# A change to a kernel

A Trainium2 kernel in Tile. Each change is traced through the code before it is run; then its result is given, and at the end why.

## The inputs

From the reference program:

~~~python
kernel_name = 'mk_seq_preln_d2_jaxref_r4_c1d18b'
~~~

The reference program's inputs, by name, type and shape:

~~~text
L0_attn_x: float32 [4, 1024, 256]
L0_attn_w_attn: float32 [256, 768]
L0_attn_b_attn: float32 [768]
L0_attn_w_proj: float32 [256, 256]
L0_attn_b_proj: float32 [256]
L0_ffn_router_w: float32 [256, 4]
L0_ffn_router_b: float32 [4]
L0_ffn_wq: float32 [4, 256, 256]
L0_ffn_bq: float32 [4, 256]
L0_ffn_wk: float32 [4, 256, 256]
L0_ffn_bk: float32 [4, 256]
L0_ffn_wv: float32 [4, 256, 256]
L0_ffn_bv: float32 [4, 256]
L0_ffn_wo: float32 [4, 256, 256]
L0_ffn_bo: float32 [4, 256]
L1_attn_Wq: float32 [256, 256]
L1_attn_Wk: float32 [256, 256]
L1_attn_Wv: float32 [256, 256]
L1_attn_Wo: float32 [256, 256]
L1_ffn_gate_w: float32 [256, 64]
L1_ffn_shared_gate_w: float32 [256, 1]
L1_ffn_shared_gate_up_w: float32 [256, 1024]
L1_ffn_shared_down_w: float32 [512, 256]
L1_ffn_expert_gate_up_w: float32 [64, 256, 256]
L1_ffn_expert_down_w: float32 [64, 128, 256]
~~~

## The kernel

This version passes the check below. Parts that the changes do not touch are left out, as marked.

~~~python
from contextlib import ExitStack
import numpy as np
import concourse.bass as bass
import concourse.tile as tile
from concourse import mybir
from concourse.masks import make_identity
from concourse._compat import with_exitstack
F32 = mybir.dt.float32
BF16 = mybir.dt.bfloat16
U32 = mybir.dt.uint32
I32 = mybir.dt.int32
AF = mybir.ActivationFunctionType
ALU = mybir.AluOpType
AX = mybir.AxisListType
PSUM = bass.MemoryType.PSUM
DRAM = bass.MemoryType.DRAM
P = 128
B, T, C = 4, 1024, 256
H, HD = 16, 16
VW = HD + 1
NG = 4
NT = T // P
NTOK = B * T
E0 = 4
E1, TOPK, CAP = 64, 8, 128
I1, IS = 128, 512
EPS = 1e-5
NEG = -1.0e12
ROW_BIAS = 16
ROW_MAX = 17
GAP = 4
XW = C + E1
NROW = NTOK + CAP
def interleave(a, b):
    streams = [s for s in (a, b) if s is not None]
    while streams:
        for s in list(streams):
            try:
                next(s)
            except StopIteration:
                streams.remove(s)
class Kernel:
    def __init__(self, ctx, tc, ins, out):
        self.tc, self.nc, self.ins, self.out = tc, tc.nc, ins, out
        nc = self.nc
        self.const = ctx.enter_context(tc.tile_pool(name="const", bufs=1))
        self.xpool = ctx.enter_context(tc.tile_pool(name="x", bufs=1))
        self.npool = ctx.enter_context(tc.tile_pool(name="xnT", bufs=2))
        self.small = ctx.enter_context(tc.tile_pool(name="small", bufs=2))
        self.lnp = ctx.enter_context(tc.tile_pool(name="ln", bufs=3))
        self.x = []
        self.xnT_of = {}
        for b in range(B):
            t = self.xpool.tile([P, NT, C], F32, tag=f"x{b}", name=f"x{b}")
# ... lines 55 to 57 left out
        self.ident = self.const.tile([P, P], F32, tag="ident", name="ident")
        make_identity(nc, self.ident)
        self.ones = self.const.tile([1, P], F32, tag="ones", name="ones")
        nc.gpsimd.memset(self.ones, 1.0)
    def layernorm(self, b, ps, rows=None, pool=None):
        for _ in self.norm(b, ps, rows, pool):
            pass
        return self.xnT_of[b]
    def norm(self, b, ps, rows=None, pool=None):
        nc = self.nc
        x = self.x[b]
        mv = self.small.tile([P, NT, 2], F32, tag="mv", name="mv")
        for i in range(NT):
            st = self.small.tile([P, 6], F32, tag="st", name="st")
            nc.vector.bn_stats(st, x[:, i, :])
            nc.vector.bn_aggr(mv[:, i, :], st)
        rstd = self.small.tile([P, NT], F32, tag="rstd", name="rstd")
# ... lines 75 to 77 left out
        shift = self.small.tile([P, NT], F32, tag="shift", name="shift")
        nc.vector.scalar_tensor_tensor(shift, mv[:, :, 0], -1.0, rstd, ALU.mult, ALU.mult)
        xnT = (pool or self.npool).tile([P, 2, T], F32, tag="xnT", name="xnT")
        for h in range(2):
            pt = ps.tile([P, 2, 4, P], F32, tag="s", name="pt")
            for q in range(4):
                i = 4 * h + q
                if rows is None:
                    xn = self.lnp.tile([P, C], F32, tag="xn", name="xn")
# ... lines 87 to 99 left out
    def open_attention(self, ctx):
        tc, nc = self.tc, self.nc
        self.ps = ctx.enter_context(tc.tile_pool(name="ps", bufs=2, space=PSUM))
        self.ps_m = ctx.enter_context(tc.tile_pool(name="ps_m", bufs=3, space=PSUM))
        self.ps_av = ctx.enter_context(tc.tile_pool(name="ps_av", bufs=1, space=PSUM))
        self.qk = ctx.enter_context(tc.tile_pool(name="qk", bufs=3))
        self.pp = ctx.enter_context(tc.tile_pool(name="pp", bufs=6))
        self.p2 = ctx.enter_context(tc.tile_pool(name="p2", bufs=2))
        held = ctx.enter_context(tc.tile_pool(name="held", bufs=1))
        self.v_buf, self.mx_buf = [], []
        for k in range(2):
            v = held.tile([P, NT, H * VW + 32 - VW], F32, tag=f"v{k}", name=f"v{k}")
            nc.gpsimd.memset(v, 1.0)
            self.v_buf.append(v)
            m = held.tile([P, 4, 4, 32], F32, tag=f"mx{k}", name=f"mx{k}")
# ... lines 115 to 117 left out
        self.ident_b = held.tile([P, P], BF16, tag="ident_b", name="ident_b")
        nc.vector.tensor_copy(self.ident_b, self.ident)
        self.mask_qk = held.tile([P, P], BF16, tag="mask_qk", name="mask_qk")
        self.mask_kq = held.tile([P, P], BF16, tag="mask_kq", name="mask_kq")
# ... lines 122 to 127 left out
    def next_v(self):
        self.n_v += 1
        return self.v_buf[self.n_v % 2]
    def project(self, w, g, xnT, name, n=NT):
        nc = self.nc
        pt = self.ps.tile([P, 2, 512], F32, tag="s", name=name)
        for h in range((n + 3) // 4):
            wd = min(512, n * P - h * 512)
            for c in range(2):
                nc.tensor.matmul(
                    pt[:, h, 0:wd],
                    lhsT=w[:, c, g * P : (g + 1) * P],
                    rhs=xnT[:, c, h * 512 : h * 512 + wd],
                    start=(c == 0),
                    stop=(c == 1),
                )
        return pt.rearrange("p h t -> p (h t)")[:, 0 : n * P]
    def project_v(self, w, xnT, v, n=NT):
        nc = self.nc
        for h in range((n + 3) // 4):
            m = min(4, n - 4 * h)
            pt = self.ps.tile([P, 4, C], F32, tag="s", name="pv")
# ... lines 150 to 164 left out
    def out_bias(self, pool, tag, bv, bo, wo):
        nc = self.nc
        col = self.p2.tile([P, 2], F32, tag="bcol", name="bcol")
        nc.sync.dma_start(out=col, in_=bv.rearrange("o (c p) -> p (o c)", p=P))
        rep = self.p2.tile([P, 2, P], F32, tag="brep", name="brep", bufs=1)
        nc.vector.tensor_copy(rep, col.unsqueeze(2).to_broadcast([P, 2, P]))
        row = self.p2.tile([P, C], F32, tag="brow", name="brow", bufs=1)
        nc.sync.dma_start(out=row, in_=bo.to_broadcast([P, C]))
        pb = self.ps_m.tile([P, 512], F32, tag="t", name="pbias")
        for c in range(2):
            nc.tensor.matmul(
                pb[:, 0:C], lhsT=rep[:, c, :], rhs=wo[:, c, :], start=(c == 0), stop=(c == 1)
            )
        out = pool.tile([P, C], F32, tag=tag, name="bias")
        nc.vector.tensor_tensor(out, pb[:, 0:C], row, ALU.add)
        return out
    def add_bias(self, b, bias):
        x = self.x[b]
        self.nc.gpsimd.tensor_tensor(x, x, bias.unsqueeze(1).to_broadcast([P, NT, C]), ALU.add)
    def units_of(self, job, causal):
        n = job["n"]
        first = n if n <= 4 else (n + 1) // 2
        halves = [(0, first * P)] + ([(first * P, (n - first) * P)] if n > first else [])
        units = []
# ... lines 189 to 202 left out
    def both(self, a, b, causal):
        nc = self.nc
        masks, after = [], []
        if a is not None:
# ... lines 207 to 213 left out
            s = self.ps.tile([P, 2, 512], F32, tag="s", name="s1")
# ... lines 215 to 229 left out
        if b is not None:
# ... lines 231 to 235 left out
            e = self.pp.tile([P, 2, 512], F32, tag="e", name="e")
            u["es"].setdefault(kt, {})[pair] = e, q0
            for jj in range(2):
                r = 32 * (2 * pair + jj)
                t = self.ps_m.tile([P, 512], F32, tag="t", name="s2")
# ... lines 241 to 254 left out
        for at, mask in masks:
# ... lines 256 to 258 left out
    def set_max(self, u):
# ... lines 260 to 268 left out
        pm = self.ps_m.tile([P, 512], F32, tag="t", name="pm")
# ... lines 270 to 276 left out
    def times_v(self, u, kt, half):
        nc = self.nc
        if kt == 0 and half == 0:
            u["av"] = self.ps_av.tile([P, 512], F32, tag="av", name="av")
        pairs = u["es"][kt] if half == 0 else u["es"].pop(kt)
        v = u["job"]["v"]
        end = u["nq"] * P
        for j in range(4):
            e, q0 = pairs[j // 2]
            mid = q0 + (end - q0 + P) // (2 * P) * P
            c0, c1 = (q0, mid) if half == 0 else (mid, end)
            if c0 == c1:
                continue
            c = (4 * u["g"] + j) * VW
            nc.tensor.matmul(
                u["av"][32 * j : 32 * j + 32, c0:c1],
                lhsT=v[:, kt, c : c + 32],
                rhs=e[:, j % 2, c0 - q0 : c1 - q0],
                start=(kt == 0 and half == 0),
                stop=(kt == u["n_kt"] - 1),
                skip_group_check=True,
            )
    def divide(self, u):
        nc = self.nc
        g, nq, i0 = u["g"], u["nq"], u["q0"] // P
        avs = self.p2.tile([P, 512], F32, tag="avs", name="avs")
        nc.scalar.copy(avs[:, 0 : nq * P], u["av"][:, 0 : nq * P])
        yield
        pt = self.ps_m.tile([P, 4, 4, 32], F32, tag="t", name="py")
        for q in range(nq):
            nc.tensor.transpose(
                pt[:, q].rearrange("p h r -> p (h r)"), avs[:, q * P : (q + 1) * P], self.ident
            )
        rec = self.p2.tile([P, 4, 4], F32, tag="rec", name="rec")
        nc.vector.reciprocal(rec[:, 0:nq], pt[:, 0:nq, :, HD])
        nc.vector.tensor_tensor(
            u["job"]["y"][:, i0 : i0 + nq, 64 * g : 64 * (g + 1)].rearrange(
                "p q (h d) -> p q h d", d=HD
            ),
            pt[:, 0:nq, :, 0:HD],
            rec[:, 0:nq].unsqueeze(3).to_broadcast([P, nq, 4, HD]),
            ALU.mult,
        )
        yield
    def project_out(self, y, wo, give, n=NT):
        nc = self.nc
        yield
        for h in range((n + 3) // 4):
            m = min(4, n - 4 * h)
            pt = self.ps.tile([P, 4, 2, P], F32, tag="s", name="pyT")
            for q in range(m):
                for c in range(2):
                    nc.tensor.transpose(
                        pt[:, q, c, :], y[:, 4 * h + q, c * P : (c + 1) * P], self.ident
                    )
            yT = self.pp.tile([P, 4, 2, P], F32, tag="e", name="yT")
            nc.scalar.copy(yT[:, 0:m], pt[:, 0:m])
            yield
            po = self.ps.tile([P, 4, C], F32, tag="s", name="po")
            for q in range(m):
                for c in range(2):
                    nc.tensor.matmul(
                        po[:, q, :], lhsT=yT[:, q, c, :], rhs=wo[:, c, :],
                        start=(c == 0), stop=(c == 1),
                    )
            give(4 * h, m, po[:, 0:m])
            yield
    def add_to_x(self, b):
        def give(i, m, po):
            xs = self.x[b][:, i : i + m, :]
            self.nc.vector.tensor_tensor(xs, po, xs, ALU.add)
        return give
    def run_attention(self, jobs, causal):
        with self.tc.manual_schedule(engines={mybir.EngineType.PE}):
            self._run_attention(jobs, causal)
    def _run_attention(self, jobs, causal):
        units = [u for job in jobs for u in self.units_of(job, causal)]
        ahead, behind, starts = [], [], {}
        for u in units:
            u["first"] = len(ahead)
            ahead += [(u, s, k == len(u["max"]) - 1) for k, s in enumerate(u["max"])]
            behind += [(u, s, k == len(u["exp"]) - 1) for k, s in enumerate(u["exp"])]
        unit = max(len(u["max"]) for u in units)
        lead = unit + min(GAP, unit)
        if len(units) == NG:
            lead = min(lead, 2 * unit - 1)
        running = []
        def begin(name, u, parts, now=False):
            if now:
                next(parts)
            running.append(parts)
            u[name] = parts
        def settle(parts):
            for _ in parts:
                pass
            if parts in running:
                running.remove(parts)
        def prepare(u):
            job = u["job"]
            job["y"] = self.p2.tile([P, NT, C], F32, tag="y", name="y", bufs=1)
            yield from job["prepare"](job)
        def make_qk(u):
            yield from u["job"]["make_qk"](u["job"], u["g"])
        def values(u):
            yield from u["job"]["values"](u["job"])
        held = []
        for u in units:
            if u["k"]:
                continue
            if u["g"] == 0:
                starts.setdefault(max(0, u["first"] - 24), []).append(("prepare", u, prepare))
            at = max(0, u["first"] - 6)
            if held[2:]:
                at = max(at, min(u["first"], held[-3] + lead))
            starts.setdefault(at, []).append(("make", u, make_qk))
            held.append(u["first"] + sum(len(o["max"]) for o in units if o["job"] is u["job"] and o["g"] == u["g"]))
        late = []
        for tick in range(len(ahead) + lead + 4):
            for name, u, f in starts.pop(tick, ()):
                begin(name, u, f(u))
            a = ahead[tick] if tick < len(ahead) else None
            b = behind[tick - lead] if 0 <= tick - lead < len(behind) else None
            if a is not None and "mx" not in a[0]:
                u = a[0]
                if u["k"] == 0:
                    if u["g"] == 0:
                        settle(u["prepare"])
                        begin("valued", u["job"], values(u))
                    settle(u["make"])
                u["qk"] = u["job"]["qk", u["g"]]
                u["mx"] = self.p2.tile([P, 4, 4, 2], F32, tag="mx", name="mx")
            if b is not None and b[1][0] == 0:
                settle(b[0]["set_max"])
            self.both(a and a[:2], b and b[:2], causal)
            if a is not None and a[2]:
                begin("set_max", a[0], self.set_max(a[0]), True)
            while late and late[0][0] <= tick:
                _, u, kt, half = late.pop(0)
                if (u["g"], u["k"], kt, half) == (0, 0, 0, 0):
                    settle(u["job"]["valued"])
                self.times_v(u, kt, half)
                if kt == u["n_kt"] - 1 and half == 1:
                    begin("divide", u, self.divide(u), True)
                    if u["g"] == NG - 1 and u["last"]:
                        begin("finish", u, u["job"]["finish"](u["job"]))
            if b is not None and len(b[0]["es"][b[1][0]]) == 2:
                late += [(tick + 2 + h, b[0], b[1][0], h) for h in range(2)]
            if running:
                parts = running[0]
                if next(parts, self) is self:
                    running.pop(0)
                else:
                    running.append(running.pop(0))
        assert not late
        while running:
            settle(running[0])
    def load_w(self, pool, name, src, width):
        t = pool.tile([P, 2, width], F32, tag=name, name=name)
        self.nc.sync.dma_start(out=t, in_=src.rearrange("(c p) n -> p c n", p=P))
        return t
    def load_row(self, pool, name, src):
        t = pool.tile([1, C], F32, tag=name, name=name)
        self.nc.sync.dma_start(out=t, in_=src)
        return t
    def layer0_attn(self):
        tc, nc, ins = self.tc, self.nc, self.ins
        wp, rp = self.w1, self.r1
        wq = self.load_w(wp, "wq", ins["a_wq"], 512)
        wk = self.load_w(wp, "wk", ins["a_wk"], 512)
        wv = self.load_w(wp, "wv", ins["a_wv"], C)
        wo = self.load_w(wp, "wo", ins["a_wo"], C)
        bq = rp.tile([P, NG], F32, tag="a_bq", name="bq")
        bk = rp.tile([P, NG], F32, tag="a_bk", name="bk")
        nc.sync.dma_start(out=bq, in_=ins["a_bq"])
        nc.sync.dma_start(out=bk, in_=ins["a_bk"])
        nc.vector.tensor_scalar(bq, bq, 0.25, None, ALU.mult)
        bias = self.out_bias(rp, "a_bias", ins["a_bv"], ins["a_bo"], wo)
        kc = self.p2.tile([P, T], F32, tag="kc", name="kc")
        nc.sync.dma_start(out=kc, in_=ins["pos_rows"])
        self.ffn_constants()
        jobs = []
        for b in range(B):
            def prepare(job, b=b):
                yield from self.norm(b, self.ps)
                job["xnT"] = self.xnT_of[b]
                self.add_bias(b, bias)
            def values(job):
                job["v"] = self.next_v()
                yield from self.project_v(wv, job["xnT"], job["v"])
            def make_qk(job, g):
                qa = self.qk.tile([P, T], F32, tag="qa", name="qa")
                ka = self.qk.tile([P, T], F32, tag="ka", name="ka")
                job["qk", g] = qa, ka
                pq = self.project(wq, g, job["xnT"], "pq")
                nc.scalar.activation(
                    qa, pq, AF.Identity, bias=bq[:, g : g + 1], scale=0.25
                )
                yield
                pk = self.project(wk, g, job["xnT"], "pk")
                nc.vector.scalar_tensor_tensor(
                    ka, pk, bk[:, g : g + 1], kc, ALU.add, ALU.add
                )
                yield
            def finish(job, b=b):
                yield from self.project_out(job["y"], wo, self.add_to_x(b))
                yield from self.route0(b)
            jobs.append(dict(n=NT, prepare=prepare, make_qk=make_qk, values=values, finish=finish))
        self.run_attention(jobs, causal=True)
    def open_ffn(self, ctx):
        tc = self.tc
        self.r1 = ctx.enter_context(tc.tile_pool(name="r1", bufs=1))
        self.rows = ctx.enter_context(tc.tile_pool(name="rows", bufs=2))
        self.w1 = ctx.enter_context(tc.tile_pool(name="w1", bufs=2))
        dram = ctx.enter_context(tc.tile_pool(name="d1", bufs=1, space=DRAM))
        self.xc = [dram.tile([E0 * T, C], F32, tag=f"xc{b}", name=f"xc{b}") for b in range(B)]
        self.routed = {}
    def ffn_constants(self):
        nc, ins, rp = self.nc, self.ins, self.r1
        self.rw = rp.tile([P, 2, E0], F32, tag="rw", name="rw")
        nc.sync.dma_start(out=self.rw, in_=ins["r_w"].rearrange("(c p) e -> p c e", p=P))
        self.rb = rp.tile([1, E0], F32, tag="rb", name="rb")
        nc.sync.dma_start(out=self.rb, in_=ins["r_b"])
        self.f_bq = rp.tile([P, E0, NG], F32, tag="bq", name="bq")
        self.f_bk = rp.tile([P, E0, NG], F32, tag="bk", name="bk")
        nc.sync.dma_start(out=self.f_bq, in_=ins["f_bq"])
        nc.sync.dma_start(out=self.f_bk, in_=ins["f_bk"])
        nc.vector.tensor_scalar(self.f_bq, self.f_bq, 0.5, None, ALU.mult)
        zeros = rp.tile([P, C], F32, tag="zeros", name="zeros")
        nc.gpsimd.memset(zeros, 0.0)
        for b in range(B):
            nc.sync.dma_start(
                out=self.xc[b].rearrange("(i p) c -> p i c", p=P),
                in_=zeros.unsqueeze(1).to_broadcast([P, E0 * NT, C]),
            )
        self.before = rp.tile([P, P], F32, tag="before", name="before")
        nc.gpsimd.memset(self.before, 1.0)
        nc.gpsimd.affine_select(
            self.before, self.before, pattern=[[1, P]], compare_op=ALU.is_gt, fill=0.0, base=0,
            channel_multiplier=-1,
        )
        self.allones = rp.tile([P, P], F32, tag="allones", name="allones")
        nc.gpsimd.memset(self.allones, 1.0)
        self.place = rp.tile([P, T], F32, tag="place", name="place")
        nc.gpsimd.iota(
            self.place, pattern=[[1, T]], base=0, channel_multiplier=0,
            allow_small_or_imprecise_dtypes=True,
        )
        self.base = rp.tile([P, E0], F32, tag="base", name="base")
        nc.gpsimd.iota(
            self.base, pattern=[[T, E0]], base=0, channel_multiplier=0,
            allow_small_or_imprecise_dtypes=True,
        )
        self.tiles = rp.tile([1, NT], F32, tag="tiles", name="tiles")
        nc.gpsimd.iota(
            self.tiles, pattern=[[P, NT]], base=0, channel_multiplier=0,
            allow_small_or_imprecise_dtypes=True,
        )
        self.neg = rp.tile([P, 1], F32, tag="neg", name="neg")
        nc.sync.dma_start(out=self.neg, in_=ins["neg_rows"])
    def route0(self, b):
        nc, rp, sm = self.nc, self.r1, self.small
        rows = self.rows.tile([P, NT, C], F32, tag="rows", name="rows")
        yield from self.norm(b, self.ps, rows)
        xnT = self.xnT_of[b]
        yield
        pl = self.ps_m.tile([P, 512], F32, tag="t", name="pl")
        lg = pl[:, 0 : NT * E0].rearrange("p (i e) -> p i e", e=E0)
        for i in range(NT):
            for c in range(2):
                nc.tensor.matmul(
                    lg[:, i, :], lhsT=xnT[:, c, i * P : (i + 1) * P], rhs=self.rw[:, c, :],
                    start=(c == 0), stop=False,
                )
            nc.tensor.matmul(lg[:, i, :], lhsT=self.ones, rhs=self.rb, start=False, stop=True)
        pr = sm.tile([P, NT, E0], F32, tag="pr", name="pr")
        self.softmax(pr, lg, E0)
        rank = sm.tile([P, NT, E0], F32, tag="rank", name="rank")
        nc.vector.memset(rank, 0.0)
        cmp = sm.tile([P, NT], F32, tag="cmp", name="cmp")
        for e in range(E0):
            for o in range(E0):
                if o == e:
                    continue
                nc.vector.tensor_tensor(
                    cmp, pr[:, :, o], pr[:, :, e], ALU.is_ge if o < e else ALU.is_gt
                )
                nc.vector.tensor_tensor(rank[:, :, e], rank[:, :, e], cmp, ALU.add)
        mem = sm.tile([P, NT, E0], F32, tag="mem", name="mem")
        nc.vector.tensor_scalar(mem, rank, 1.5, None, ALU.is_lt)
        counts = sm.tile([P, NT + 1, E0], F32, tag="counts", name="counts")
        nc.gpsimd.memset(counts[:, 0, :], 0.0)
        for i in range(NT):
            nc.gpsimd.tensor_tensor(counts[:, i + 1, :], counts[:, i, :], mem[:, i, :], ALU.add)
        yield
        yield
        pc = self.ps_m.tile([P, 512], F32, tag="t", name="pc")
        nb = NT * E0
        nc.tensor.matmul(
            pc[:, 0:nb], lhsT=self.before, rhs=mem.rearrange("p i e -> p (i e)"),
            start=True, stop=False,
        )
        nc.tensor.matmul(
            pc[:, 0:nb], lhsT=self.allones, rhs=counts[:, 0:NT, :].rearrange("p i e -> p (i e)"),
            start=False, stop=True,
        )
        nc.tensor.matmul(
            pc[:, nb : nb + E0], lhsT=self.allones, rhs=counts[:, NT, :], start=True, stop=True
        )
        cnt = rp.tile([P, E0], F32, tag=f"cnt{b}", name="cnt")
        nc.vector.tensor_copy(cnt, pc[:, nb : nb + E0])
        more = sm.tile([1, E0, NT], F32, tag="more", name="more")
        nc.vector.tensor_tensor(
            more, cnt[0:1, :].unsqueeze(2).to_broadcast([1, E0, NT]),
            self.tiles.unsqueeze(1).to_broadcast([1, E0, NT]), ALU.is_gt,
        )
        nf = sm.tile([1, E0], F32, tag="nf", name="nf")
        nc.vector.tensor_reduce(nf, more, AX.X, ALU.add)
        n_tiles = rp.tile([1, E0], I32, tag=f"n{b}", name="n")
        nc.vector.tensor_copy(n_tiles, nf)
        at = sm.tile([P, NT, E0], F32, tag="at", name="at")
        nc.vector.tensor_tensor(
            at, pc[:, 0:nb].rearrange("p (i e) -> p i e", e=E0),
            self.base.unsqueeze(1).to_broadcast([P, NT, E0]), ALU.add,
        )
        dest = rp.tile([P, NT, 2], U32, tag=f"dest{b}", name="dest")
        wt = rp.tile([P, NT, 2], F32, tag=f"wt{b}", name="wt")
        df = sm.tile([P, NT, 2], F32, tag="df", name="df")
        for k in range(2):
            for out, val in ((df, at), (wt, pr)):
                t = sm.tile([P, NT, E0], F32, tag="of_k", name="of_k")
                nc.vector.scalar_tensor_tensor(t, rank, float(k), val, ALU.is_equal, ALU.mult)
                nc.vector.tensor_reduce(out[:, :, k], t, AX.X, ALU.add)
        nc.vector.tensor_copy(dest, df)
        for i in range(NT):
            for k in range(2):
                nc.gpsimd.indirect_dma_start(
                    out=self.xc[b][:, :],
                    out_offset=bass.IndirectOffsetOnAxis(ap=dest[:, i, k : k + 1], axis=0),
                    in_=rows[:, i, :], in_offset=None,
                )
        self.routed[b] = dict(cnt=cnt, n=n_tiles, dest=dest, wt=wt)
        yield
    def softmax(self, out, logits, n):
        nc = self.nc
        m = self.small.tile([P, NT], F32, tag="sm_m", name="sm_m")
        nc.vector.tensor_reduce(m, logits, AX.X, ALU.max)
        nc.vector.tensor_tensor(out, logits, m.unsqueeze(2).to_broadcast([P, NT, n]), ALU.subtract)
        nc.scalar.activation(out, out, AF.Exp)
        nc.vector.tensor_reduce(m, out, AX.X, ALU.add)
        nc.vector.reciprocal(m, m)
        nc.vector.tensor_tensor(out, out, m.unsqueeze(2).to_broadcast([P, NT, n]), ALU.mult)
    def layer0_ffn(self):
        tc, nc, ins = self.tc, self.nc, self.ins
        wp = self.w1
        EN = mybir.EngineType
        on = [EN.PE, EN.Activation, EN.DVE, EN.SP]
        biases = []
        for e in range(E0):
            wo = self.load_w(wp, "wo", ins["f_wo"][e], C)
            biases.append(self.out_bias(self.r1, f"bias{e}", ins["f_bv"][e], ins["f_bo"][e], wo))
        for b in range(B):
            r = self.routed[b]
            for e in range(E0):
                w = dict(
                    q=self.load_w(wp, "wq", ins["f_wq"][e], 512),
                    k=self.load_w(wp, "wk", ins["f_wk"][e], 512),
                    v=self.load_w(wp, "wv", ins["f_wv"][e], C),
                    o=self.load_w(wp, "wo", ins["f_wo"][e], C),
                )
                rows = self.rows.tile([P, NT, C], F32, tag="rows", name="xr")
                nc.sync.dma_start(
                    out=rows, in_=self.xc[b][e * T : (e + 1) * T, :].rearrange("(i p) c -> p i c", p=P)
                )
                kc = self.p2.tile([P, T], F32, tag="kc", name="kc")
                nc.gpsimd.tensor_scalar(
                    kc, self.place, r["cnt"][:, e : e + 1], self.neg, ALU.is_ge, ALU.mult
                )
                count = nc.values_load(
                    r["n"][0:1, e : e + 1], engines=on,
                    min_val=0, max_val=NT,
                    skip_runtime_bounds_check_because="a sum of NT comparisons",
                )
                index = {k: count for k in on}
                for n in tc.Switch(index, NT + 1):
                    if n:
                        self.expert0(b, e, n, w, rows, kc, biases[e])
                if b and e == 0:
                    self.combine0(b - 1)
        self.combine0(B - 1)
    def expert0(self, b, e, n, w, rows, kc, bias):
        nc = self.nc
        def prepare(job):
            xT = self.npool.tile([P, 2, T], F32, tag="xnT", name="xT")
            for h in range((n + 3) // 4):
                m = min(4, n - 4 * h)
                pt = self.ps.tile([P, 2, 4, P], F32, tag="s", name="pt")
                for q in range(m):
                    for c in range(2):
                        nc.tensor.transpose(
                            pt[:, c, q, :], rows[:, 4 * h + q, c * P : (c + 1) * P], self.ident
                        )
                nc.scalar.copy(
                    xT[:, :, h * 512 : h * 512 + m * P].rearrange("p c (q t) -> p c q t", t=P),
                    pt[:, :, 0:m, :],
                )
                yield
            job["xnT"] = xT
        def values(job):
            job["v"] = self.next_v()
            yield from self.project_v(w["v"], job["xnT"], job["v"], n)
        def make_qk(job, g):
            qa = self.qk.tile([P, T], F32, tag="qa", name="qa")
            ka = self.qk.tile([P, T], F32, tag="ka", name="ka")
            job["qk", g] = qa, ka
            pq = self.project(w["q"], g, job["xnT"], "pq", n)
            nc.scalar.activation(
                qa[:, 0 : n * P], pq, AF.Identity, bias=self.f_bq[:, e, g : g + 1], scale=0.5
            )
            yield
            pk = self.project(w["k"], g, job["xnT"], "pk", n)
            nc.vector.scalar_tensor_tensor(
                ka[:, 0 : n * P], pk, self.f_bk[:, e, g : g + 1], kc[:, 0 : n * P], ALU.add, ALU.add
            )
            yield
        def give(i, m, po):
            os = self.pp.tile([P, 4, C], F32, tag="e", name="os")
            nc.vector.tensor_tensor(
                os[:, 0:m], po, bias.unsqueeze(1).to_broadcast([P, m, C]), ALU.add
            )
            r0 = e * T + i * P
            nc.sync.dma_start(
                out=self.xc[b][r0 : r0 + m * P, :].rearrange("(i p) c -> p i c", p=P), in_=os[:, 0:m]
            )
        job = dict(
            n=n, prepare=prepare, make_qk=make_qk, values=values,
            finish=lambda job: self.project_out(job["y"], w["o"], give, n),
        )
        self.run_attention([job], causal=False)
    def combine0(self, b):
        nc, r = self.nc, self.routed[b]
        for i in range(NT):
            for k in range(2):
                g = self.lnp.tile([P, C], F32, tag="xn", name="g")
                nc.gpsimd.indirect_dma_start(
                    out=g, out_offset=None, in_=self.xc[b][:, :],
                    in_offset=bass.IndirectOffsetOnAxis(ap=r["dest"][:, i, k : k + 1], axis=0),
                )
                xs = self.x[b][:, i, :]
                nc.vector.scalar_tensor_tensor(
                    xs, g, r["wt"][:, i, k : k + 1], xs, ALU.mult, ALU.add
                )
    def layer1_attn(self):
        tc, nc, ins = self.tc, self.nc, self.ins
        with tc.tile_pool(name="w2", bufs=1) as wp:
            wq = self.load_w(wp, "wq", ins["b_wq"], 512)
            wqs = self.load_w(wp, "wqs", ins["b_wqs"], 512)
            wk = self.load_w(wp, "wk", ins["b_wk"], 512)
            wks = self.load_w(wp, "wks", ins["b_wks"], 512)
            wv = self.load_w(wp, "wv", ins["b_wv"], C)
            wo = self.load_w(wp, "wo", ins["b_wo"], C)
            cos = wp.tile([P, T], F32, tag="cos", name="cos")
            sin = wp.tile([P, T], F32, tag="sin", name="sin")
            one = wp.tile([P, 1], F32, tag="one", name="one")
            nc.sync.dma_start(out=cos, in_=ins["cos_rows"])
            nc.sync.dma_start(out=sin, in_=ins["sin_rows"])
            nc.sync.dma_start(out=one, in_=ins["one_rows"])
            jobs = []
            for b in range(B):
                def prepare(job, b=b):
                    yield from self.norm(b, self.ps)
                    job["xnT"] = self.xnT_of[b]
                def values(job):
                    job["v"] = self.next_v()
                    yield from self.project_v(wv, job["xnT"], job["v"])
                def make_qk(job, g):
                    xnT = job["xnT"]
                    qa = self.qk.tile([P, T], F32, tag="qa", name="qa")
                    ka = self.qk.tile([P, T], F32, tag="ka", name="ka")
                    job["qk", g] = qa, ka
                    for a, w, ws in ((qa, wq, wqs), (ka, wk, wks)):
                        t = self.p2.tile([P, T], F32, tag="kc", name="rot")
                        pa = self.project(w, g, xnT, "pa")
                        if a is qa:
                            nc.vector.scalar_tensor_tensor(a, pa, 0.25, cos, ALU.mult, ALU.mult)
                        else:
                            nc.vector.scalar_tensor_tensor(a, pa, one, cos, ALU.add, ALU.mult)
                        yield
                        pb = self.project(ws, g, xnT, "pb")
                        nc.vector.scalar_tensor_tensor(
                            t, pb, 0.25 if a is qa else 1.0, sin, ALU.mult, ALU.mult
                        )
                        nc.gpsimd.tensor_tensor(a, a, t, ALU.add)
                        yield
                jobs.append(dict(
                    n=NT, prepare=prepare, make_qk=make_qk, values=values,
                    finish=lambda job, b=b: self.project_out(job["y"], wo, self.add_to_x(b)),
                ))
            self.run_attention(jobs, causal=True)
    def layer1_ffn(self):
        tc, nc, ins, out = self.tc, self.nc, self.ins, self.out
        with ExitStack() as ctx:
            ps = ctx.enter_context(tc.tile_pool(name="ps3", bufs=2, space=PSUM))
            psb = ctx.enter_context(tc.tile_pool(name="ps3b", bufs=1, space=PSUM))
            wp = ctx.enter_context(tc.tile_pool(name="w3", bufs=1))
            ep = ctx.enter_context(tc.tile_pool(name="e3", bufs=4))
            p2 = ctx.enter_context(tc.tile_pool(name="p3", bufs=2))
            p4 = ctx.enter_context(tc.tile_pool(name="p4", bufs=4))
            rp = ctx.enter_context(tc.tile_pool(name="r3", bufs=1))
            xp = ctx.enter_context(tc.tile_pool(name="xnT3", bufs=B))
            dp = ctx.enter_context(tc.tile_pool(name="d3", bufs=1, space=DRAM))
            xd = dp.tile([NROW, XW], F32, tag="xd", name="xd")
# ... lines 788 to 790 left out
            sdw = wp.tile([P, IS // P, C], F32, tag="sdw", name="sdw")
            nc.sync.dma_start(out=sdw, in_=ins["sd_w"].rearrange("(f p) c -> p f c", p=P))
            before = wp.tile([P, P], F32, tag="before", name="before")
# ... lines 794 to 798 left out
            allones = wp.tile([P, P], F32, tag="allones", name="allones")
            nc.gpsimd.memset(allones, 1.0)
            slots = wp.tile([P, P], F32, tag="slots", name="slots")
# ... lines 802 to 805 left out
            parts = wp.tile([P, NTOK // P, 3], BF16, tag="parts", name="parts")
# ... lines 807 to 815 left out
            comb = wp.tile([3, 2], F32, tag="comb", name="comb")
            nc.sync.dma_start(out=comb, in_=ins["comb"])
            spare = wp.tile([P, 1], F32, tag="spare", name="spare")
# ... lines 819 to 822 left out
            nspare = wp.tile([P, 1], F32, tag="nspare", name="nspare")
            nc.vector.tensor_scalar(nspare, spare, -1.0, None, ALU.mult)
            zeros = wp.tile([P, XW], F32, tag="zeros", name="zeros")
# ... lines 826 to 829 left out
            def load(e):
                gu = ep.tile([P, 2, 2 * I1], F32, tag="gu", name="gu")
                nc.sync.dma_start(out=gu, in_=ins["e_gu"][e].rearrange("(c p) f -> p c f", p=P))
                dn = ep.tile([P, C], F32, tag="dn", name="dn")
                nc.sync.dma_start(out=dn, in_=ins["e_dn"][e])
                weights[e] = gu, dn
            slot_of, xnTs = [], []
            count = rp.tile([P, E1], F32, tag="count0", name="count0")
            nc.vector.memset(count, 0.0)
            psg = psb.tile([P, 512], F32, tag="psg", name="psg")
            for b in range(B):
                rows = p2.tile([P, NT, XW], F32, tag="rows", name="rows")
                xnT = self.layernorm(b, ps, rows, xp)
                xnTs.append(xnT)
                pl = ps.tile([P, NT, E1], F32, tag="a", name="pl3")
# ... lines 845 to 856 left out
                pr = p2.tile([P, NT, E1], F32, tag="pr", name="pr3")
                self.softmax(pr, pl, E1)
                mem = p2.tile([P, NT, E1], F32, tag="mem", name="mem3")
                v8 = p2.tile([P, NT, TOPK], F32, tag="v8", name="v8")
# ... lines 861 to 864 left out
                total = self.small.tile([P, NT], F32, tag="total", name="total")
# ... lines 866 to 874 left out
                counts = p2.tile([P, NT, E1], F32, tag="counts", name="counts")
                for i in range(NT):
                    nc.gpsimd.tensor_copy(counts[:, i, :], count)
                    after = rp.tile([P, E1], F32, tag=f"count{(i + 1) % 2}", name="count")
                    nc.gpsimd.tensor_tensor(after, count, mem[:, i, :], ALU.add)
                    count = after
                pc = ps.tile([P, NT, E1], F32, tag="a", name="pc")
# ... lines 882 to 884 left out
                so = rp.tile([P, NT, E1], F32, tag=f"so{b}", name="so")
                nc.vector.scalar_tensor_tensor(so, pc, 1.0, mem, ALU.add, ALU.mult)
                slot_of.append(so)
            sig = wp.tile([P, NTOK // P], F32, tag="sig", name="sig")
            nc.scalar.activation(sig, psg[:, 0 : NTOK // P], AF.Sigmoid)
            def shared():
                for b in range(B):
                    for h in range(2):
                        xs = xnTs[b][:, :, h * 512 : (h + 1) * 512]
                        act = p2.tile([P, IS // P, 512], F32, tag="act", name="act")
                        for f in range(IS // P):
                            pgu = ps.tile([P, 2, 512], F32, tag="s", name="pgu")
# ... lines 897 to 905 left out
                            sl = p2.tile([P, 512], F32, tag="sl", name="sl")
# ... lines 907 to 909 left out
                        po = ps.tile([P, 4, C], F32, tag="s", name="po3")
                        os = p2.tile([P, 4, C], F32, tag="os", name="os")
# ... lines 912 to 929 left out
            def find(quad):
                pi = ps.tile([P, 512], F32, tag="a", name="pi")
                for k in range(NTOK // P):
                    b, i = divmod(k, NT)
                    hot = p4.tile([P, 4, P], BF16, tag="hot", name="hot")
# ... lines 935 to 946 left out
                found = p2.tile([3, 512], F32, tag="found", name="found")
                nc.scalar.copy(found, pi[0:3, :])
                pn = ps.tile([P, 512], F32, tag="a", name="pn")
# ... lines 950 to 954 left out
                num = p2.tile([P, 4, 2], F32, tag="num", name="num")
                nc.vector.tensor_copy(num, pn[:, 0:8].rearrange("p (e n) -> p e n", n=2))
                nf = p2.tile([P, 4], F32, tag="nf", name="nf")
# ... lines 958 to 960 left out
                idx = p2.tile([P, 4], U32, tag="idx", name="idx")
# ... lines 962 to 966 left out
            def experts(quad):
                for k in range(4):
# ... lines 969 to 971 left out
                    xg = p4.tile([P, XW], F32, tag="xg", name="xg")
# ... lines 973 to 976 left out
                    pt = ps.tile([P, 2, P], F32, tag="a", name="pt3")
                    for c in range(2):
                        nc.tensor.transpose(pt[:, c, :], xg[:, c * P : (c + 1) * P], self.ident)
                    xT = p2.tile([P, 2, P], F32, tag="xT", name="xT")
                    nc.scalar.copy(xT, pt)
                    ph = ps.tile([P, 2, P], F32, tag="a", name="ph")
# ... lines 983 to 988 left out
                    sl = p2.tile([P, P], F32, tag="sle", name="sle")
                    nc.scalar.activation(sl, ph[:, 0, :], AF.Silu)
                    ac = p2.tile([P, P], F32, tag="ace", name="ace")
                    nc.vector.tensor_tensor(ac, sl, ph[:, 1, :], ALU.mult)
                    po = ps.tile([P, C], F32, tag="a", name="poe")
                    nc.tensor.matmul(po, lhsT=ac, rhs=dn, start=True, stop=True)
                    ye = p4.tile([P, C], F32, tag="ye", name="ye")
# ... lines 996 to 1005 left out
def tile_kernel(ctx, tc, ins, out):
    k = Kernel(ctx, tc, ins, out)
    with ExitStack() as att:
        k.open_attention(att)
        with ExitStack() as ffn:
            k.open_ffn(ffn)
            k.layer0_attn()
            k.layer0_ffn()
        k.layer1_attn()
    k.layer1_ffn()
def _strips(w):
    w = np.asarray(w)
    out = np.zeros((*w.shape[:-1], H, 32), w.dtype)
    out[..., :HD] = w.reshape(*w.shape[:-1], H, HD)
    return out.reshape(*w.shape[:-1], H * 32)
def _by_row(v, bias_row=None, max_row=0.0):
    v = v.reshape(H, 32).copy()
    if bias_row is not None:
        v[:, ROW_BIAS] = bias_row
    v[:, ROW_MAX] = max_row
    return np.ascontiguousarray(v.reshape(NG, P).T)
def _swapped(w):
    return w.reshape(w.shape[0], -1, 2)[:, :, ::-1].reshape(w.shape)
# ... lines 1029 to 1048 left out
    return dict(pos_rows=pos_rows, cos_rows=cos_rows, sin_rows=sin_rows, one_rows=one_rows, neg_rows=neg_rows, comb=comb)
# ... lines 1050 to 1060 left out
        f_wq=_strips(n["L0_ffn_wq"]), f_wk=_strips(n["L0_ffn_wk"]), f_wv=n["L0_ffn_wv"],
        f_wo=n["L0_ffn_wo"],
        f_bq=np.stack([_by_row(bq[e], 2.0) for e in range(E0)], 1),
        f_bk=np.stack([_by_row(bk[e], None, 1.0) for e in range(E0)], 1),
        f_bv=n["L0_ffn_bv"][:, None], f_bo=n["L0_ffn_bo"][:, None],
# ... lines 1066 to 1074 left out
def build(arrays):
    import concourse.bacc as bacc
    nc = bacc.Bacc("TRN2", target_bir_lowering=False, num_devices=1)
    ins = {
        k: nc.dram_tensor(f"in_{k}", a.shape, mybir.dt.from_np(a.dtype), kind="ExternalInput").ap()
        for k, a in arrays.items()
    }
    out = nc.dram_tensor("out_rows", (NROW, C), F32, kind="ExternalOutput").ap()
    with tile.TileContext(nc) as tc:
        tile_kernel(tc, ins, out)
    return nc
def kernel(**inputs):
    from concourse.bass_utils import run_bass_kernel_spmd as _run
    arrays = _layout(inputs)
    nc = build(arrays)
    r = _run(nc, [{f"in_{k}": a for k, a in arrays.items()}], core_ids=[0])
    return r.results[0]["out_rows"][:NTOK].reshape(B, T, C)
~~~

## The check

Each version is built for the chip and then run in the instruction-level simulator with its race detector on. The run must end, and the outputs must be finite and agree with the reference within bounds. A version can fail by a data race, a semaphore race, a deadlock, NaN or inf, wrong values, a read of memory that it has not written, or a refusal by the build. The simulator fills memory that was never written with NaN and refuses most reads of bytes that still belong to an earlier tile. Tile gives a tile its slot at its first write; tiles of one tag take their slots in the order in which the code first writes them, while other ready work may be reordered; a deadlock over slots is found when the kernel is built. The race detector takes semaphore waits and drains, with what follows from them, as order. Queue order serves between TensorE's matmuls and transposes, except in the row-tile case below; on another engine it does not order a compute instruction's write after an earlier compute instruction's read, whatever the distance. It also counts as data races, when nothing orders them, two engines on one PSUM bank and 32-partition quadrant, reads included; two matmuls from different row tiles of one tiling mode into one bank and quadrant; and two Pool instructions in which different Q7 cores both read or both write the same 16 partitions, the cores being counted from each operand's start partition. A wait on an engine's compute instruction covers its earlier compute instructions. Most reads of SBUF or PSUM bytes last written under another tensor's name are refused, padding included.

## Change 1, to the kernel above

~~~diff
--- before.py
+++ after.py
@@ -358,7 +358,7 @@
             behind += [(u, s, k == len(u["exp"]) - 1) for k, s in enumerate(u["exp"])]
         unit = max(len(u["max"]) for u in units)
         lead = unit + min(GAP, unit)
-        if len(units) == NG:
+        if len(units) == NG * len(jobs):
             lead = min(lead, 2 * unit - 1)
         running = []
         def begin(name, u, parts, now=False):
@@ -372,19 +372,35 @@
             if parts in running:
                 running.remove(parts)
         def prepare(u):
-            job = u["job"]
-            job["y"] = self.p2.tile([P, NT, C], F32, tag="y", name="y", bufs=1)
-            yield from job["prepare"](job)
+            yield from u["job"]["prepare"](u["job"])
+        def divide(u):
+            parts = self.divide(u)
+            next(parts)
+            yield
+            if "y" not in u["job"]:
+                if ended:
+                    settle(ended[-1])
+                u["job"]["y"] = self.p2.tile([P, NT, C], F32, tag="y", name="y", bufs=1)
+            yield from parts
         def make_qk(u):
             yield from u["job"]["make_qk"](u["job"], u["g"])
         def values(u):
             yield from u["job"]["values"](u["job"])
+        def finish(u):
+            for o in units:
+                if o["job"] is u["job"]:
+                    settle(o["divide"])
+            yield from u["job"]["finish"](u["job"])
         held = []
+        ended = []
+        before = 0
         for u in units:
             if u["k"]:
                 continue
             if u["g"] == 0:
-                starts.setdefault(max(0, u["first"] - 24), []).append(("prepare", u, prepare))
+                at = max(u["first"] - 24, before)
+                before = u["first"]
+                starts.setdefault(at, []).append(("prepare", u, prepare))
             at = max(0, u["first"] - 6)
             if held[2:]:
                 at = max(at, min(u["first"], held[-3] + lead))
@@ -416,9 +432,10 @@
                     settle(u["job"]["valued"])
                 self.times_v(u, kt, half)
                 if kt == u["n_kt"] - 1 and half == 1:
-                    begin("divide", u, self.divide(u), True)
+                    begin("divide", u, divide(u), True)
                     if u["g"] == NG - 1 and u["last"]:
-                        begin("finish", u, u["job"]["finish"](u["job"]))
+                        begin("finish", u, finish(u))
+                        ended.append(u["finish"])
             if b is not None and len(b[0]["es"][b[1][0]]) == 2:
                 late += [(tick + 2 + h, b[0], b[1][0], h) for h in range(2)]
             if running:
@@ -501,6 +518,7 @@
         nc.sync.dma_start(out=self.f_bq, in_=ins["f_bq"])
         nc.sync.dma_start(out=self.f_bk, in_=ins["f_bk"])
         nc.vector.tensor_scalar(self.f_bq, self.f_bq, 0.5, None, ALU.mult)
+        self.n_of = rp.tile([1, B, E0], F32, tag="n_of", name="n_of")
         zeros = rp.tile([P, C], F32, tag="zeros", name="zeros")
         nc.gpsimd.memset(zeros, 0.0)
         for b in range(B):
@@ -589,10 +607,7 @@
             more, cnt[0:1, :].unsqueeze(2).to_broadcast([1, E0, NT]),
             self.tiles.unsqueeze(1).to_broadcast([1, E0, NT]), ALU.is_gt,
         )
-        nf = sm.tile([1, E0], F32, tag="nf", name="nf")
-        nc.vector.tensor_reduce(nf, more, AX.X, ALU.add)
-        n_tiles = rp.tile([1, E0], I32, tag=f"n{b}", name="n")
-        nc.vector.tensor_copy(n_tiles, nf)
+        nc.vector.tensor_reduce(self.n_of[:, b, :], more, AX.X, ALU.add)
         at = sm.tile([P, NT, E0], F32, tag="at", name="at")
         nc.vector.tensor_tensor(
             at, pc[:, 0:nb].rearrange("p (i e) -> p i e", e=E0),
@@ -614,7 +629,7 @@
                     out_offset=bass.IndirectOffsetOnAxis(ap=dest[:, i, k : k + 1], axis=0),
                     in_=rows[:, i, :], in_offset=None,
                 )
-        self.routed[b] = dict(cnt=cnt, n=n_tiles, dest=dest, wt=wt)
+        self.routed[b] = dict(cnt=cnt, dest=dest, wt=wt)
         yield
     def softmax(self, out, logits, n):
         nc = self.nc
@@ -627,45 +642,49 @@
         nc.vector.tensor_tensor(out, out, m.unsqueeze(2).to_broadcast([P, NT, n]), ALU.mult)
     def layer0_ffn(self):
         tc, nc, ins = self.tc, self.nc, self.ins
-        wp = self.w1
-        EN = mybir.EngineType
-        on = [EN.PE, EN.Activation, EN.DVE, EN.SP]
-        biases = []
+        nf = self.small.tile([1, E0], F32, tag="nf", name="nmax")
+        nc.vector.tensor_reduce(nf, self.n_of.rearrange("o b e -> o e b"), AX.X, ALU.max)
+        n_tiles = self.r1.tile([1, E0], I32, tag="n", name="n")
+        nc.vector.tensor_copy(n_tiles, nf)
+        def load(e):
+            wp = self.w1
+            return dict(
+                q=self.load_w(wp, "wq", ins["f_wq"][e], 512),
+                k=self.load_w(wp, "wk", ins["f_wk"][e], 512),
+                v=self.load_w(wp, "wv", ins["f_wv"][e], C),
+                o=self.load_w(wp, "wo", ins["f_wo"][e], C),
+            )
+        w = load(0)
         for e in range(E0):
-            wo = self.load_w(wp, "wo", ins["f_wo"][e], C)
-            biases.append(self.out_bias(self.r1, f"bias{e}", ins["f_bv"][e], ins["f_bo"][e], wo))
+            bias = self.out_bias(self.r1, f"bias{e}", ins["f_bv"][e], ins["f_bo"][e], w["o"])
+            following = load(e + 1) if e + 1 < E0 else None
+            count = nc.values_load(
+                n_tiles[0:1, e : e + 1], min_val=0, max_val=NT,
+                skip_runtime_bounds_check_because="a sum of NT comparisons",
+            )
+            for n in tc.Switch(count, NT + 1):
+                if n:
+                    jobs = [self.expert0(b, e, n, w, bias) for b in range(B)]
+                    self.run_attention(jobs, causal=False)
+            w = following
         for b in range(B):
-            r = self.routed[b]
-            for e in range(E0):
-                w = dict(
-                    q=self.load_w(wp, "wq", ins["f_wq"][e], 512),
-                    k=self.load_w(wp, "wk", ins["f_wk"][e], 512),
-                    v=self.load_w(wp, "wv", ins["f_wv"][e], C),
-                    o=self.load_w(wp, "wo", ins["f_wo"][e], C),
-                )
-                rows = self.rows.tile([P, NT, C], F32, tag="rows", name="xr")
-                nc.sync.dma_start(
-                    out=rows, in_=self.xc[b][e * T : (e + 1) * T, :].rearrange("(i p) c -> p i c", p=P)
-                )
-                kc = self.p2.tile([P, T], F32, tag="kc", name="kc")
-                nc.gpsimd.tensor_scalar(
-                    kc, self.place, r["cnt"][:, e : e + 1], self.neg, ALU.is_ge, ALU.mult
-                )
-                count = nc.values_load(
-                    r["n"][0:1, e : e + 1], engines=on,
-                    min_val=0, max_val=NT,
-                    skip_runtime_bounds_check_because="a sum of NT comparisons",
-                )
-                index = {k: count for k in on}
-                for n in tc.Switch(index, NT + 1):
-                    if n:
-                        self.expert0(b, e, n, w, rows, kc, biases[e])
-                if b and e == 0:
-                    self.combine0(b - 1)
-        self.combine0(B - 1)
-    def expert0(self, b, e, n, w, rows, kc, bias):
+            self.combine0(b)
+    def expert0(self, b, e, n, w, bias):
         nc = self.nc
+        cnt = self.routed[b]["cnt"]
         def prepare(job):
+            rows = self.rows.tile([P, NT, C], F32, tag="rows", name="xr")
+            nc.sync.dma_start(
+                out=rows[:, 0:n],
+                in_=self.xc[b][e * T : e * T + n * P, :].rearrange("(i p) c -> p i c", p=P),
+            )
+            kc = self.p2.tile([P, T], F32, tag="kc", name="kc")
+            nc.gpsimd.tensor_scalar(
+                kc[:, 0 : n * P], self.place[:, 0 : n * P], cnt[:, e : e + 1], self.neg,
+                ALU.is_ge, ALU.mult,
+            )
+            job["kc"] = kc
+            yield
             xT = self.npool.tile([P, 2, T], F32, tag="xnT", name="xT")
             for h in range((n + 3) // 4):
                 m = min(4, n - 4 * h)
@@ -695,7 +714,8 @@
             yield
             pk = self.project(w["k"], g, job["xnT"], "pk", n)
             nc.vector.scalar_tensor_tensor(
-                ka[:, 0 : n * P], pk, self.f_bk[:, e, g : g + 1], kc[:, 0 : n * P], ALU.add, ALU.add
+                ka[:, 0 : n * P], pk, self.f_bk[:, e, g : g + 1], job["kc"][:, 0 : n * P],
+                ALU.add, ALU.add
             )
             yield
         def give(i, m, po):
@@ -704,14 +724,13 @@
                 os[:, 0:m], po, bias.unsqueeze(1).to_broadcast([P, m, C]), ALU.add
             )
             r0 = e * T + i * P
-            nc.sync.dma_start(
+            nc.gpsimd.dma_start(
                 out=self.xc[b][r0 : r0 + m * P, :].rearrange("(i p) c -> p i c", p=P), in_=os[:, 0:m]
             )
-        job = dict(
+        return dict(
             n=n, prepare=prepare, make_qk=make_qk, values=values,
             finish=lambda job: self.project_out(job["y"], w["o"], give, n),
         )
-        self.run_attention([job], causal=False)
     def combine0(self, b):
         nc, r = self.nc, self.routed[b]
         for i in range(NT):
~~~

### Trace

**Step 1. The hunks in order.**
- `len(units) == NG * len(jobs)`: the lead cap now covers several unsplit jobs.
- `y` (`p2`, bufs=1) moves from `prepare` to a wrapped `divide`. The wrapped `finish` settles its job's divides. `prepare` starts no earlier than the previous job's `first`.
- Main loop: the wrapped `divide` and `finish` are used, with an `ended` list.
- `n_of` [1,B,E0] F32 in `r1`, written by `route0`; the `n{b}` tiles go.
- `layer0_ffn`: the maximum over b per expert, one Switch per expert with `NT + 1` cases, and four jobs per `run_attention`. All engines take the index.
- `expert0`: `rows` and `kc` are made in `prepare`; the store moves to the Pool queue; a job is returned.

**Step 2. Are the counts written before they are read?** `nc.vector.tensor_reduce(self.n_of[:, b, :], more, AX.X, ALU.add)` writes [1,4] for each of b=0..3, under the name `n_of`. `layer0_ffn` follows the whole of `layer0_attn`, whose `while running` loop finishes every route. The reduction over "o e b" reads 16 written values. Closed.

**Step 3. Do values hold when a batch has fewer tiles than n?** Rows past a batch's count hold the zeros stored by `ffn_constants`. `kc` is NEG at positions at or beyond `cnt`. The gathers in `combine0` use only `dest` rows, so surplus rows are never read. `rows[:, 0:n]` covers every tile that `prepare` transposes. Closed.

**Step 4. Are `rows` and `kc` safe across four jobs?** Each has two slots. `prepare` of job j+1 starts at or after job j's `first`, so at most two jobs' tiles are live. The `kc` operands are SBUF on Pool, and the `os` store is SBUF to DRAM. Both are legal.

**Step 5. Can the generators enter one another?** If job j's first divide were resumed only after `ended.append(u["finish"])` for j itself, `settle(ended[-1])` would enter a running generator. This, and the slots below, needs a hand run for the tightest case, n=1. The Switch builds it whatever the data.

**Step 6. Sizes for n=1.** `units_of` is partly left out. The printed `len(b[0]["es"][b[1][0]]) == 2` gives two exp steps per key tile, hence 2 per unit. `assert not late` within `len(ahead) + lead + 4` ticks requires about as many max steps. With `s1` as [P,2,512] and four heads, 2 is taken. So unit=2, 16 units, and lead = min(4, 3) = 3. Unit U has max ticks 2U and 2U+1, exp ticks 2U+3 and 2U+4, `times_v` at 2U+6 and 2U+7, and its divide `dU` begins at 2U+7. Makes `mU` start at 2U-1 for U≥3. Each tick resumes one entry of `running`, after `times_v` has been issued.

**Step 7. First trips.** Tick 0: p0 and m0 are settled. p1 is resumed at 2, 4 and by 6, so `xnT` exists when m4 begins at 7. d0 begins at 7 and is resumed at 9, creating job 0's `y`. f0 begins at 13, so step 5 closes for job 0.

**Step 8. Which slots does a pending divide hold?** `divide` does `avs = self.p2.tile(..., tag="avs", ...)`, with 2 slots, and `nc.scalar.copy(avs..., u["av"]...)`, then yields. The transposes that free `avs` come only on the next resumption. `u["av"]` is in `ps_av`, bufs=1, so the next unit's first `times_v` needs the previous copy done. PE is under `manual_schedule`, so PE order is code order. Question: can a third `avs` copy wait for transposes placed behind the next `times_v`?

**Step 9. Middle trips.**
- Tick 11: d2 begins. Tick 12 resumes d1.
- Tick 13: d3 and f0 begin; d0 ends. Pending transposes: d2, d3.
- Tick 14: p2 is resumed.
- Tick 15: d4 begins, the third copy; d2 is resumed in that tick, ahead of `times_v` at 16. Fits.
- Tick 16: p3 and val2 join the queue, m8 and p2 are settled, d1 ends. The queue is d3, f0, sm7, d4, d2, p3, val2.
- Tick 17: d5 begins; pending are d3, d4, d5. d3 is resumed, ahead of 18. Fits.
- Tick 18: f0 is resumed and settles d2 and d3. The queue is d4, p3, val2, sm8, d5, f0.
- Tick 19: d6 begins; d4 is resumed, settles f0, makes job 1's `y` and transposes. Fits, and f1 has not begun. The queue is p3, val2, d5, m10, sm9, d6, d4.

**Step 10. Ticks 20 to 22.** Tick 20: m10 is settled and p3 is resumed. Tick 21: sm9 is settled, m11 and sm10 join, d7 and f1 begin. Pending are d5, d6, d7, so d7's copy must wait for d5 or d6 to be transposed. The entry resumed in tick 21 is val2, which frees no `avs`. Tick 22: m11 is settled, then `late` holds unit 8, kt 0, half 0. `settle(u["job"]["valued"])` runs and `times_v` issues the first write of a new `av`. Only after that does the tick resume d5.

The cycle: `times_v` of unit 8 on PE waits for the single `av` slot, held until d7's copy has run. d7's copy waits for an `avs` slot, held by d5 and d6. Their transposes are on PE behind that `times_v`. Nothing else frees either slot.

**Step 11. Does the run hang on unseen yields?** val2 costs one resumption however many yields `project_v` has. val0 ending earlier only lets p1 finish sooner, and the queue at tick 7 is unchanged. `set_max` parts are settled at the exp tick either way. The old code with one job had only d0 to d3 and no following job's prepare and values in the queue.

**Step 12. The remaining places.** Larger n gives longer units, with more resumptions between divides, so the queue drains better there. The Pool store reads `os` after the DVE write as a tracked dependency, and `xc` is a tracked tile. No race shows.

**Step 13. Forecast.** Counts, masks and the reentrancy check close. The certain-order fault is the n=1 case: `avs` with 2 slots, `av` with 1, and PE in code order. It should be met while the kernel is built, before any data matter. The residual doubt is the left-out step count of `units_of`. A slot deadlock is expected.

Verdict before the run: it deadlocks (chance of passing: 17 in 100).

### Result

The version deadlocked.

~~~text
DeadlockException: Deadlock detected!
Tile avs_9602 (needed by I-9603, InstTensorCopy from kernel.py::303) is waiting for a slot of tag 'avs' (without tag= or offset=, a tile's tag is its name) of pool 'p2' (bufs=2); all of that tag's slots are held by avs_9488, avs_9537.
Tile av_9630 (needed by I-9631, InstMatmult from kernel.py::291) is waiting for a slot of tag 'av' (without tag= or offset=, a tile's tag is its name) of pool 'ps_av' (bufs=1); all of that tag's slots are held by av_9578.
If the tiles on a line above must be live at the same time, raise bufs= for their tag or give some of them another tag.
  line 1108, in kernel: nc = build(arrays)
  line 1102, in build: with tile.TileContext(nc) as tc:
~~~

## Trying a fix

Step 10 found it. The copy I-9603 needs avs_9602 while avs_9488 and avs_9537 fill bufs=2; the matmul I-9631 needs av_9630 while av_9578 holds bufs=1. A repair must place an older divide's transposes before each third copy, whatever the queue.

~~~diff
--- before.py
+++ after.py
@@ -394,4 +394,5 @@
         held = []
         ended = []
+        divided = []
         before = 0
         for u in units:
@@ -433,5 +434,8 @@
                 self.times_v(u, kt, half)
                 if kt == u["n_kt"] - 1 and half == 1:
+                    if divided[1:]:
+                        settle(divided[-2])
                     begin("divide", u, divide(u), True)
+                    divided.append(u["divide"])
                     if u["g"] == NG - 1 and u["last"]:
                         begin("finish", u, finish(u))
~~~

Before each new `avs` copy the divide two units back is finished, so at most one older `avs` awaits its transposes, for every n. The call comes from the main loop, so no generator enters itself; a job's first divide ends before its own finish is appended. No memory is added. The settle may run a whole finish early, with its `s`, `t` and `e` tiles; that, and later Switch cases the first deadlock hid, is the residual risk. Chance of passing: 77 in 100.

The patched version passed the check.

The run confirms that the deadlock is gone and no second fault shows, in the simulator only, as the patched version was not run on a chip. The patch cures the fault and keeps the four jobs together. It gives up some spreading: a settled divide, and at times a whole previous finish, is issued in one stretch. "A repair must place" is too strong: issuing the transposes before the next unit's first `times_v` would also break this ring.

## Why change 1 failed

The rule that decides the case: a slot is given at a tile's first write, and under `manual_schedule` PE takes its instructions in code order, so PE work that frees a slot must not stand behind PE work that waits, through other engines, for that slot. The first half comes from the check, the second from the code. The message names tags and slots but neither the case nor the units; n=1 is likely.

Before change 1 each expert call had one job of four groups, so no following job's `prepare` and `values` shared `running` with its divides.

On a chip. The build stops while the instructions are being ordered, so no program exists and nothing reaches a chip.

The trace in hindsight. Steps 8 to 10 decided it, and the message bears out their two tags.

Step 4 holds for `rows` and `kc`: the last `make_qk` of job j-1, which is the last reader of its `kc`, is settled before job j's `first`, and job j's `rows` are read only in its `prepare`, which is settled at that tick before job j+1's `prepare` is resumed.

Step 9 is consistent with the printed queue rules. Step 6 inferred two max steps because `units_of` is partly left out, and the tick table, including which unit deadlocks, rests on that and on unseen yields. Step 12's finding that no race shows is borne out by the patched version in the simulator.

To carry over. When several short jobs are merged into one generator queue with PE in code order, follow each copy that finds all slots of its tag held, for every job length that is built. The PE work that frees a slot for it must be issued before the next PE work that waits for that copy. More copies begun than bufs is not a fault in itself: at ticks 15 and 17 of the trace a third copy is waiting, and the transposes that free its slot still come ahead of the next `times_v`.
